# A change to a kernel

A Trainium2 kernel in raw Bass. Each change is traced through the code before it is run; then its result is given, and at the end why.

## The inputs

The reference program's inputs, by name, type and shape:

~~~text
x: float32 [128, 64, 128]
ctx_1024: float32 [128, 64, 128]
itok_BxS_0_4095: int32 [128, 64]
itok_BxS_0_511: int32 [128, 64]
L0_xattn_Wq: float32 [128, 128]
L0_xattn_bq: float32 [128]
L0_xattn_Wk: float32 [128, 128]
L0_xattn_bk: float32 [128]
L0_xattn_Wv: float32 [128, 128]
L0_xattn_bv: float32 [128]
L0_xattn_Wo: float32 [128, 128]
L0_xattn_bo: float32 [128]
L0_ffn_w1: float32 [512, 128]
L0_ffn_b1: float32 [512]
L0_ffn_w2: float32 [128, 512]
L0_ffn_b2: float32 [128]
L1_xattn_Wq: float32 [128, 128]
L1_xattn_bq: float32 [128]
L1_xattn_Wk: float32 [128, 128]
L1_xattn_bk: float32 [128]
L1_xattn_Wv: float32 [128, 128]
L1_xattn_bv: float32 [128]
L1_xattn_Wo: float32 [128, 128]
L1_xattn_bo: float32 [128]
L1_ffn_sim_matrix: float32 [128, 16]
L1_ffn_gates: float32 [16]
L1_ffn_q_proj: float32 [16, 128, 128]
L1_ffn_k_proj: float32 [16, 128, 128]
L1_ffn_v_proj: float32 [16, 128, 128]
L1_ffn_o_proj: float32 [16, 128, 128]
L2_xattn_Wq: float32 [128, 128]
L2_xattn_Wkv: float32 [16, 128]
L2_xattn_Wc: float32 [128, 128]
L2_ffn_attn_nw: float32 [128]
L2_ffn_attn_nb: float32 [128]
L2_ffn_wg: float32 [128, 8]
L2_ffn_inter_w: float32 [8, 128, 512]
L2_ffn_inter_b: float32 [8, 512]
L2_ffn_output_w: float32 [8, 512, 128]
L2_ffn_output_b: float32 [8, 128]
L2_ffn_res_inter_w: float32 [128, 512]
L2_ffn_res_inter_b: float32 [512]
L2_ffn_res_output_w: float32 [512, 128]
L2_ffn_res_output_b: float32 [128]
L2_ffn_res_coef: float32 [128, 2]
L3_xattn_kv_pos_ids: int32 [64]
L3_xattn_Wq: float32 [128, 128]
L3_xattn_Wkv: float32 [128, 256]
L3_xattn_Wo: float32 [128, 128]
L3_ffn_W_in: float32 [128, 512]
L3_ffn_b_in: float32 [512]
L3_ffn_W_out: float32 [512, 128]
L3_ffn_b_out: float32 [128]
~~~

## The kernel

This version passes the check below. Parts that the changes do not touch are left out, as marked.

~~~python
from contextlib import ExitStack
from collections import namedtuple
import concourse.bass as bass
import numpy as np
from concourse import mybir
ALU = mybir.AluOpType
ACT = mybir.ActivationFunctionType
AX_X = mybir.AxisListType.X
F32 = mybir.dt.float32
BF16 = mybir.dt.bfloat16
I32 = mybir.dt.int32
P = 128
D = 128
S = 64
H = 16
HD = D // H
TG = 4
GT = TG * P
# ... lines 19 to 24 left out
LN_EPS = 1e-5
NEG = -1e30
ROUND = 12582912.0
# ... lines 28 to 32 left out
class Chain:
    def __init__(self, eng, sem, i=None, per=0):
        self.eng, self.sem, self.i, self.per, self.n = eng, sem, i, per, 0
    def did(self, ins):
        ins.then_inc(self.sem, 1)
        self.n += 1
        return self.n
    def wait(self, n=None):
        n = self.n if n is None else n
        self.eng.wait_ge(self.sem, n if self.i is None else self.per * self.i + n)
    def close(self):
        assert self.i is None or self.per == self.n, f"a round has {self.n} steps, not {self.per}"
def wait(eng, sem, value):
    if not isinstance(value, int) or value > 0:
        eng.wait_ge(sem, value)
def settle(eng, k):
    eng.sem_inc(k.settled, 1)
def pipeline(eng, count, parts, unroll=2, behind=2):
# ... lines 51 to 71 left out
def sems(nc, ctx, phase, names):
    s = namedtuple("Semaphores", names)(*(nc.alloc_semaphore(f"{phase}_{n}") for n in names.split()))
    def give_back():
        nc.clear_and_free_semaphores(list(s))
        nc.all_engine_barrier()
    ctx.callback(give_back)
    return s
# ... lines 79 to 81 left out
def finish_stats_dve(dve, k, s):
    dve.tensor_scalar(k.rstd[:, :], k.mv[:, :, 1], LN_EPS, None, ALU.add).then_inc(s.var_ready, 1)
    dve.wait_ge(s.std_ready, 1)
    dve.reciprocal(k.rstd[:, :], k.rstd[:, :]).then_inc(s.rstd_ready, 1)
    dve.wait_ge(s.rstd_ready, 1)
def layernorm(dve, k, h, g):
    for j in range(TG):
        t = TG * g + j
        last = dve.tensor_scalar(h[:, j, :], k.x[:, t, :], k.mv[:, t, 0:1], k.rstd[:, bass.ds(t, 1)],
                                 ALU.subtract, ALU.mult)
    return last
# ... lines 93 to 123 left out
    chain = Chain(dve, s.stats_chain, g, tiles)
# ... lines 125 to 151 left out
def phase_start(nc, k):
    with ExitStack() as ctx:
        PIECES = 4
        TP = k.NT // PIECES
# ... lines 156 to 158 left out
        block = ctx.enter_context(nc.Block())
        @block.sync
        def _(sp):
            x = k.dram["x"].rearrange("(t p) c -> p t c", p=P)
            for n in range(PIECES):
                sp.dma_start(k.x[:, TP * n:TP * n + TP, :], x[:, TP * n:TP * n + TP, :]).then_inc(loaded[n], 16)
            sp.dma_start(k.consts[:, :], k.dram["consts"]).then_inc(s.consts, 16)
        @block.gpsimd
        def _(pool):
            pool.memset(k.pad[:, :], 0.0).then_inc(k.started, 1)
# ... lines 169 to 187 left out
def phase_l0_attention(nc, k):
    d = k.dram
    with ExitStack() as ctx:
        def sb(name, shape, dt=F32):
            return ctx.enter_context(nc.sbuf_tensor(f"l0a_{name}", shape, dt))
# ... lines 193 to 196 left out
        bias = sb("bias", [P, 3 * D])
# ... lines 198 to 218 left out
        block = ctx.enter_context(nc.Block())
        @block.sync
        def _(sp):
            for n, name in enumerate(("L0_xattn_Wq", "L0_xattn_Wk", "L0_xattn_Wv", "L0_xattn_Wo")):
                sp.dma_start(w[:, n, :], d[name]).then_inc(s.weights, 16)
            sp.dma_start(bias[:, :], d["L0_xattn_bqko"]).then_inc(s.weights, 16)
            sp.dma_start(bv[:, :], d["L0_xattn_bv"]).then_inc(s.weights, 16)
            def load(g, m):
                wait(sp, s.v_psum, g - 1)
                wait(sp, s.ctx_loaded, 16 * g)
                sp.dma_start(ctxT[:, m, :], d["ctxT"][:, bass.ds(g * GT, GT)]).then_inc(s.ctx_loaded, 16)
            pipeline(sp, k.NG, [(0, load)])
        @block.tensor
        def _(pe):
# ... lines 233 to 237 left out
            def turn(g, m):
# ... lines 239 to 291 left out
        def _(act):
# ... lines 293 to 295 left out
            def norm(g, m):
                wait(act, s.hT_psum, g)
                settle(act, k)
                for j in range(TG):
                    t = TG * g + j
                    last = act.activation(h[:, j, :], k.x[:, bass.ds(t, 1), :], ACT.Identity, bias=shift[:, bass.ds(t, 1)],
                                          scale=k.rstd[:, bass.ds(t, 1)])
# ... lines 303 to 326 left out
        def _(pool):
            def copy_mv(g, m):
                pool.wait_ge(s.stats_ready, g + 1)
                settle(pool, k)
                pool.tensor_copy(k.mv[:, bass.ds(TG * g, TG), :], k.mvn[:, 0]).then_inc(s.mv_copied, 1)
            pipeline(pool, k.NG, [(3, copy_mv)])
# ... lines 333 to 398 left out
def phase_l0_ffn(nc, k):
    d = k.dram
    FC = F0 // P
    RING4 = 4
    with ExitStack() as ctx:
        def sb(name, shape, dt=F32):
            return ctx.enter_context(nc.sbuf_tensor(f"l0f_{name}", shape, dt))
# ... lines 406 to 433 left out
        AMAX, R, STEP, LEVELS, BACK, MEAN, POWER, FACTOR = range(8)
        block = ctx.enter_context(nc.Block())
# ... lines 436 to 450 left out
        def _(pe):
# ... lines 452 to 463 left out
            def up(g, m):
# ... lines 465 to 487 left out
        def _(act):
# ... lines 489 to 497 left out
            def gelu(g, m):
# ... lines 499 to 510 left out
            def scale(g, m):
# ... lines 512 to 547 left out
        def _(dve):
# ... lines 549 to 566 left out
            def levels(chain, scal, mean):
                amax, r, step, levels = (scal[:, n, :] for n in (AMAX, R, STEP, LEVELS))
                chain.wait(chain.did(dve.tensor_tensor(amax, amax, r, ALU.mult)))
                chain.wait(chain.did(dve.tensor_scalar(amax, amax, 1e-5, None, ALU.max)))
                chain.did(dve.tensor_scalar(step, amax, mean, 1.0 / 127.0, ALU.mult, ALU.mult))
                chain.wait(chain.did(dve.reciprocal(levels, amax)))
                chain.wait(chain.did(dve.tensor_scalar(levels, levels, 127.0, None, ALU.mult)))
# ... lines 574 to 627 left out
def attention_core(nc, k, name, r, softmax_scale, wo_name, mask=None, bo=None):
    assert k.NT % TG == 0
    with ExitStack() as ctx:
        def sb(n, shape, dt=F32):
            return ctx.enter_context(nc.sbuf_tensor(f"{name}_{n}", shape, dt))
# ... lines 633 to 639 left out
        top = sb("top", [P, 16])
# ... lines 641 to 645 left out
        block = ctx.enter_context(nc.Block())
        scores = k.banks[:, 0:4, 0:4 * S].rearrange("p a (b n) -> p a b n", n=S)
        oT_psum, sum_psum = ps[6][:, 0:P], ps[6][:, P:2 * P]
        y_psum = ps[7].rearrange("p (t c) -> p t c", c=D)
        @block.sync
        def _(sp):
            sp.dma_start(wo[:, :], k.dram[wo_name]).then_inc(s.weights, 16)
            sp.dma_start(orow[:, :], k.dram[bo or "zero_row"]).then_inc(s.weights, 16)
# ... lines 654 to 691 left out
        def _(pe):
# ... lines 693 to 709 left out
            def turn(t, j):
# ... lines 711 to 740 left out
        def _(act):
            def copy_pT(t, j):
                act.wait_ge(s.pT_psum, t + 1)
                wait(act, s.o_psum, t - 1)
                act.copy(pT[:, j % 2].rearrange("p a n -> p (a n)"), k.banks[:, 4:6, :].rearrange("p a n -> p (a n)")).then_inc(s.pT_ready, 1)
            def exp(t, j):
                act.wait_ge(s.centred, t + 1)
                all_heads = prob[:, j % 2].rearrange("p a n -> p (a n)")
                act.activation(all_heads, all_heads, ACT.Exp, scale=softmax_scale).then_inc(s.exp_ready, 1)
            pipeline(act, k.NT, [(2, copy_pT), (1, exp)], unroll=TG)
# ... lines 751 to 790 left out
def residents(nc, k, ctx, name, segments=None):
# ... lines 792 to 806 left out
class AttentionCore:
    def __init__(self, nc, k, ctx, s, name, softmax_scale, bias=None, v_pairs=H // 2):
        def sb(n, shape, dt=F32):
            return ctx.enter_context(nc.sbuf_tensor(f"{name}_{n}", shape, dt))
        self.k, self.s, self.scale, self.bias, self.v_pairs = k, s, softmax_scale, bias, v_pairs
# ... lines 812 to 815 left out
        self.top = sb("top", [P, H])
# ... lines 817 to 825 left out
        self.y_psum = ps[5].rearrange("p (t c) -> p t c", c=D)
# ... lines 827 to 847 left out
    def turn(self, pe, t, r):
# ... lines 849 to 881 left out
        act.activation(all_heads, all_heads, ACT.Exp, scale=self.scale).then_inc(s.exp_ready, 1)
# ... lines 883 to 909 left out
        chain = Chain(dve, s.stats_chain, tile, 1)
# ... lines 911 to 942 left out
        def sb(name, shape, dt=F32):
            return ctx.enter_context(nc.sbuf_tensor(f"l1a_{name}", shape, dt))
        s = sems(nc, ctx, "l1a", CORE_SEMS + "var_ready std_ready rstd_ready bk_ready cleared ctx_loaded hT_psum hT_ready q_psum k_psum v_psum row_psum row_ready")
        orow = sb("orow", [P, D])
        core = AttentionCore(nc, k, ctx, s, "l1a", float(HD) ** -0.5, orow[:, :])
# ... lines 948 to 956 left out
        block = ctx.enter_context(nc.Block())
# ... lines 958 to 971 left out
        def _(pool):
            core.clear_v(pool, s.cleared)
            pool.wait_ge(s.row_ready, 1)
            pipeline(pool, k.NT, [(8, lambda t, r: core.copy_mv(pool, t, r)), (1, lambda t, r: core.add_bias(pool, t, r))],
                     unroll=RING, behind=8)
# ... lines 977 to 1080 left out
def phase_l1_ffn(nc, k):
# ... lines 1082 to 1085 left out
    with ExitStack() as ctx:
        def sb(name, shape, dt=F32):
            return ctx.enter_context(nc.sbuf_tensor(f"l1f_{name}", shape, dt))
# ... lines 1089 to 1118 left out
        block = ctx.enter_context(nc.Block())
# ... lines 1120 to 1137 left out
        def _(pool):
            pipeline(pool, k.NG, [(2, lambda g, m: xb_pool(pool, k, s, g, m)),
                                  (3, lambda g, m: x_copy_pool(pool, k, s, g, m))])
        @block.tensor
        def _(pe):
            pe.wait_ge(s.weights, 16 * 6)
            pe.wait_ge(s.w_chain, 1)
            pe.matmul(h_bank[:, 0:E], k.ones, sim[:, 1, :], start=True, stop=True).then_inc(s.sim_sums, 1)
            pe.wait_ge(s.sim_root, 1)
            def turn(g):
                pe.wait_ge(s.h_ready, g + 1)
                wait(pe, s.rw_ready, g)
                four_transposes(pe, k, h_bank, h).then_inc(s.hT_psum, 1)
# ... lines 1151 to 1187 left out
            def out(g, e):
# ... lines 1189 to 1191 left out
                pe.matmul(out_bank, w[:, 3, e, :], ae[:, e % NB, :], start=(e == 0), stop=(e == E - 1)).then_inc(s.y_psum, 1)
            def turn_y(g):
                pe.wait_ge(s.yT_ready, g + 1)
                wait(pe, s.xn_ready, g)
# ... lines 1196 to 1219 left out
        def _(act):
# ... lines 1221 to 1226 left out
            def copy_hT(g, m):
                act.wait_ge(s.hT_psum, g + 1)
# ... lines 1229 to 1245 left out
            def exp(g):
                act.wait_ge(s.c_ready, g + 1)
                act.activation(prob[:, :, :], prob[:, :, :], ACT.Exp, scale=float(D) ** -0.5).then_inc(s.exp_ready, 1)
# ... lines 1249 to 1255 left out
            def copy_yT(g):
                act.wait_ge(s.y_psum, E * (g + 1))
# ... lines 1258 to 1277 left out
        def _(dve):
# ... lines 1279 to 1286 left out
            chain.wait(chain.did(dve.tensor_tensor(rnorm[:, :], k.rstd[:, :], k.rstd[:, :], ALU.mult)))
            chain.wait(chain.did(dve.tensor_tensor(rnorm[:, :], rnorm[:, :], k.mv[:, :, 1], ALU.mult)))
            dve.tensor_scalar(rnorm[:, :], rnorm[:, :], float(D), 1e-12, ALU.mult, ALU.add).then_inc(s.norm_var, 1)
            dve.wait_ge(s.sim_root, 1)
            chain.wait(chain.did(dve.reciprocal(sim[:, 1, :], sim[:, 1, :])))
# ... lines 1292 to 1297 left out
            def norm(g):
                wait(dve, s.hT_psum, g)
                layernorm(dve, k, h, g).then_inc(s.h_ready, 1)
            def gate(g, chain, part):
# ... lines 1302 to 1312 left out
                elif part == 3:
# ... lines 1314 to 1319 left out
                    dve.tensor_tensor(shifted, shifted, wide(first_top), ALU.subtract).then_inc(s.shift_ready, 1)
# ... lines 1321 to 1338 left out
            def weigh_ao(g, m, e):
                if e == 0:
                    dve.wait_ge(s.ao_ready, g + 1)
                wait(dve, s.y_psum, E * g + e - NB + 1)
                dve.tensor_tensor(ae[:, e % NB, :], aoT[:, m, :], rwb[:, m, e, :], ALU.mult).then_inc(s.ae_ready, 1)
            def centre(g):
                dve.wait_ge(s.score_psum, g + 1)
                sc = att_bank.rearrange("p (t n) -> p t n", n=P)
                dve.tensor_reduce(c1[:, 0, :], sc, AX_X, ALU.max).then_inc(s.c_chain, 1)
# ... lines 1348 to 1351 left out
            def normalise(g):
                dve.wait_ge(s.exp_ready, g + 1)
                dve.tensor_reduce(c1[:, 1, :], prob[:, :, :], AX_X, ALU.add).then_inc(s.c_chain, 1)
                dve.wait_ge(s.c_chain, 3 * g + 2)
                dve.reciprocal(c1[:, 2, :], c1[:, 1, :]).then_inc(s.c_chain, 1)
# ... lines 1357 to 1359 left out
            def new_x(g, m):
                dve.wait_ge(s.yt_psum, g + 1)
                def add(xn):
                    dve.tensor_tensor(xn, k.xb[:, m], y_bank.rearrange("p (t c) -> p t c", c=D), ALU.add).then_inc(s.xn_ready, 1)
# ... lines 1364 to 1383 left out
def phase_l2_attention(nc, k):
    with ExitStack() as ctx:
        def sb(name, shape, dt=F32):
            return ctx.enter_context(nc.sbuf_tensor(f"l2c_{name}", shape, dt))
        s = sems(nc, ctx, "l2a", CORE_SEMS + "var_ready std_ready rstd_ready cleared shift_ready ctx_loaded h_ready hT_psum hT_ready "
                 "q_psum q_copied choice_psum hot_chain hot_ready kvw_ready hotT_psum hotT_ready k_psum v_psum v_copied")
        core = AttentionCore(nc, k, ctx, s, "l2a", float(HD) ** -0.5, v_pairs=2)
# ... lines 1391 to 1400 left out
        top = sb("top", [P, TG])
# ... lines 1402 to 1409 left out
        block = ctx.enter_context(nc.Block())
# ... lines 1411 to 1413 left out
        def _(sp):
            for dst, name in ((wq, "L2_xattn_WqT"), (wkv, "L2_xattn_WkvT"), (core.wo, "L2_xattn_WcT")):
                sp.dma_start(dst[:, :], k.dram[name]).then_inc(s.weights, 16)
            def load(g, u):
                wait(sp, s.kvw_ready, TG * (g - 1))
                wait(sp, s.ctx_loaded, 16 * g)
                sp.dma_start(ctxT[:, u, :], k.dram["ctxT"][:, bass.ds(g * GT, GT)]).then_inc(s.ctx_loaded, 16)
            pipeline(sp, k.NG, [(0, load)])
        @block.gpsimd
        def _(pool):
            pool.memset(hot[:, :, :].rearrange("p t n -> p (t n)"), 0.0).then_inc(s.cleared, 1)
            core.clear_v(pool, s.cleared)
            def keep_q(at, u):
                pool.wait_ge(s.q_copied, at + TG)
                wait(pool, s.score_psum, at - TG)
                pool.tensor_copy(core.qT[:, u, :], q[:, u, :]).then_inc(s.q_ready, TG)
            pipeline(pool, k.NT, [(16, lambda t, r: core.copy_mv(pool, t, r)), (9, at_group(keep_q))], unroll=RING, behind=8)
        @block.tensor
        def _(pe):
            pe.wait_ge(s.weights, WEIGHTS)
            pe.wait_ge(s.cleared, 2)
            def turn(at, u):
                pe.wait_ge(s.h_ready, at + TG)
                wait(pe, s.k_ready, at - TG)
                four_transposes(pe, k, q_bank, h).then_inc(s.hT_psum, TG)
# ... lines 1439 to 1475 left out
        def _(act):
            finish_stats_act(act, k, s)
            act.wait_ge(s.shift_ready, 1)
            def norm(at, u):
                wait(act, s.hT_psum, at)
                settle(act, k)
                for n in range(TG):
                    last = act.activation(h[:, n, :], k.x[:, bass.ds(at + n, 1), :], ACT.Identity, bias=shift[:, bass.ds(at + n, 1)],
                                          scale=k.rstd[:, bass.ds(at + n, 1)])
                last.then_inc(s.h_ready, TG)
            def copy_hT(at, u):
                act.wait_ge(s.hT_psum, at + TG)
# ... lines 1488 to 1494 left out
            def copy_kvw(at, u):
# ... lines 1496 to 1498 left out
                act.copy(kw[:, :, :, :], kvw[:, :, 0:HD].unsqueeze(2).to_broadcast([P, TG, H, HD])).then_inc(s.kvw_ready, TG)
# ... lines 1500 to 1558 left out
def l3_projections(nc, k, r):
    NP = k.NT + 1
    with ExitStack() as ctx:
        def sb(name, shape, dt=F32):
            return ctx.enter_context(nc.sbuf_tensor(f"l3p_{name}", shape, dt))
        s = sems(nc, ctx, "l3p", "var_ready std_ready rstd_ready weights t_chain angles_ready trig_ready table_ready ctx_loaded "
# ... lines 1565 to 1582 left out
        block = ctx.enter_context(nc.Block())
        @block.sync
        def _(sp):
            for dst, name in ((wq, "L3_xattn_Wq2"), (wk, "L3_xattn_Wk2"), (wv, "L3_xattn_Wv"), (posi, "positions"), (segi, "segments")):
                sp.dma_start(dst[:, :], k.dram[name]).then_inc(s.weights, 16)
            def load(g, m):
                wait(sp, s.v_psum, g - 1)
                wait(sp, s.ctx_loaded, 48 * g)
                group = k.dram["ctxT"][:, bass.ds(g * GT, GT)]
                sp.dma_start(ctxT[:, m, :], group).then_inc(s.ctx_loaded, 16)
                for copy in range(2):
                    sp.dma_start(ctx2[:, m, :, copy, :], group.rearrange("c (q n) -> c q n", n=S)).then_inc(s.ctx_loaded, 16)
            pipeline(sp, k.NG, [(0, load)])
        @block.tensor
        def _(pe):
            pe.wait_ge(s.weights, 16 * 5)
            def turn(g, m):
                pe.wait_ge(s.h_ready, g + 1)
                wait(pe, s.hT_ready, g)
                wait(pe, s.q_stored, g - 2)
                four_transposes(pe, k, ps[0], h).then_inc(s.hT_psum, 1)
            def both(bank, lhsT, w):
                for j in range(TG):
                    last = pe.matmul(ps[bank + j // 2][:, 2 * D * (j % 2):2 * D * (j % 2) + 2 * D], lhsT[:, P * j:P * j + P], w[:, :],
                                     start=True, stop=True)
                return last
            def project(g, m):
                pe.wait_ge(s.ctx_loaded, 48 * (g + 1))
                wait(pe, s.k_roped, g)
                both(4, ctxT[:, m], wk).then_inc(s.k_psum, 1)
                pe.wait_ge(s.hT_ready, g + 1)
                wait(pe, s.q_roped, g)
                both(2, hT[:, m], wq).then_inc(s.q_psum, 1)
# ... lines 1616 to 1628 left out
            pipeline(pe, k.NG, [(0, turn), (2, turn_k), (2, turn_q), (1, project)])
        @block.scalar
        def _(act):
# ... lines 1632 to 1635 left out
            def copy_hT(g, m):
                act.wait_ge(s.hT_psum, g + 1)
                wait(act, s.q_psum, g - 1)
                act.copy(hT[:, m, :], ps[0]).then_inc(s.hT_ready, 1)
            def store_k(g, m):
                act.wait_ge(s.kT_psum, g + 1)
                settle(act, k)
                act.copy(r.kT[:, bass.ds(GT * g, GT)], ps[1]).then_inc(s.k_stored, 1)
            def store_q(g, m):
                act.wait_ge(s.qT_psum, g + 1)
                settle(act, k)
# ... lines 1647 to 1649 left out
        def _(dve):
            finish_stats_dve(dve, k, s)
            dve.wait_ge(s.weights, 16 * 5)
            chain = Chain(dve, s.t_chain)
# ... lines 1654 to 1659 left out
            go(dve.tensor_tensor(sin, pos[:, :].unsqueeze(2).to_broadcast([P, NP, HALF]), k.frequency.unsqueeze(1).to_broadcast([P, NP, HALF]), ALU.mult))
            go(dve.tensor_scalar(turns[:, 0], sin, 1 / (2 * np.pi), ROUND, ALU.mult, ALU.add))
            go(dve.tensor_scalar(turns[:, 0], turns[:, 0], ROUND, None, ALU.subtract))
# ... lines 1663 to 1670 left out
            for half in range(2):
                dims = slice(HALF * half, HALF * half + HALF)
# ... lines 1673 to 1675 left out
            def norm(g, m):
                wait(dve, s.hT_psum, g)
                layernorm(dve, k, h, g).then_inc(s.h_ready, 1)
            def rope(out, bank, cos, sin, chain, done):
                for b in range(2):
                    tiles = slice(2 * b, 2 * b + 2)
# ... lines 1682 to 1688 left out
            def rope_k(g, m):
# ... lines 1690 to 1692 left out
                chain = Chain(dve, s.k_chain, g, 8)
                rope(kr, 4, *(lambda j, a=a: table[:, a, k.NT, :].unsqueeze(1).to_broadcast([P, H, HD]) for a in range(2)),
                     chain, s.k_roped)
                chain.close()
            def rope_q(g, m):
# ... lines 1698 to 1700 left out
                chain = Chain(dve, s.q_chain, g, 8)
                rope(qr, 2, *(lambda j, a=a: table[:, a, bass.ds(TG * g + j, 1), :].to_broadcast([P, H, HD]) for a in range(2)),
                     chain, s.q_roped)
                chain.close()
# ... lines 1705 to 1708 left out
def l3_masks(nc, k, r, masks):
    with ExitStack() as ctx:
        s = sems(nc, ctx, "l3m", "chain")
        away = ctx.enter_context(nc.sbuf_tensor("l3m_away", [P, k.NT, S], F32))
        far = ctx.enter_context(nc.sbuf_tensor("l3m_far", [P, k.NT, S], F32))
        block = ctx.enter_context(nc.Block())
        @block.vector
        def _(dve):
            chain = Chain(dve, s.chain)
            chain.wait(chain.did(dve.tensor_tensor(away[:, :, :], k.count64.unsqueeze(1).to_broadcast([P, k.NT, S]),
                                                   r.segments[:, :].unsqueeze(2).to_broadcast([P, k.NT, S]), ALU.subtract)))
            chain.wait(chain.did(dve.tensor_scalar(far[:, :, :], away[:, :, :], float(-LOOKBACK), NEG, ALU.is_lt, ALU.mult)))
            chain.wait(chain.did(dve.tensor_scalar(away[:, :, :], away[:, :, :], 0.0, NEG, ALU.is_gt, ALU.mult)))
            chain.wait(chain.did(dve.tensor_tensor(masks[:, :, :], away[:, :, :], far[:, :, :], ALU.add)))
def phase_l3_attention(nc, k):
    with ExitStack() as ctx:
# ... lines 1725 to 1730 left out
        def copy(pool, t, par, used):
            wait(pool, used, t - 1)
            settle(pool, k)
            pool.tensor_copy(mask_b[:, par], masks[:, bass.ds(t, 1), :]).then_inc(ready, 1)
        def rhs(pe, t, par):
            pe.wait_ge(ready, t + 1)
            return mask_b[:, par].unsqueeze(1).to_broadcast([P, 4, S])
        attention_core(nc, k, "l3a", r, float(HD) ** -0.5, "L3_xattn_Wo", Mask(rhs=rhs, copy=copy))
W_MOST = 127.0
A_MOST = 32767.0
def phase_l3_ffn(nc, k):
    FC = F0 // P
    with ExitStack() as ctx:
        def sb(name, shape, dt=F32):
            return ctx.enter_context(nc.sbuf_tensor(f"l3f_{name}", shape, dt))
        w = namedtuple("L3Ffn", "in_T win wout scale b_in b_out most inv hidden")(
            in_T=sb("in_T", [P, FC, D]), win=sb("win", [P, FC, P], BF16), wout=sb("wout", [P, FC, D]),
            scale=sb("scale", [P, 4, FC]), b_in=sb("b_in", [P, FC]), b_out=sb("b_out", [P, D]),
            most=sb("most", [P, 4]), inv=sb("inv", [P, 4]), hidden=sb("hidden", [P, FC, k.NT * P]))
        l3_ffn_scales(nc, k, w)
        l3_ffn_up(nc, k, w)
        l3_ffn_down(nc, k, w)
def most_of_all(pool, s, w, n):
    pool.wait_ge(s.most_ready, 1)
    pool.partition_all_reduce(w.inv[:, n:n + 1], w.most[:, n:n + 1], P, bass.bass_isa.ReduceOp.max).then_inc(s.all_ready, 1)
def activation_scale(dve, chain, w, n):
    chain.wait(chain.did(dve.tensor_scalar(w.inv[:, n:n + 1], w.inv[:, n:n + 1], 1e-8, None, ALU.max)))
    chain.wait(chain.did(dve.reciprocal(w.most[:, n:n + 1], w.inv[:, n:n + 1])))
    chain.did(dve.tensor_scalar(w.most[:, n:n + 1], w.most[:, n:n + 1], A_MOST, None, ALU.mult))
# ... lines 1760 to 1769 stand in the diff
            for dst, name in ((w.in_T, "L3_ffn_W_inT"), (w.wout, "L3_ffn_W_out")):
                sp.dma_start(dst[:, :, :].rearrange("p a b -> p (a b)"), k.dram[name]).then_inc(s.weights, 16)
            for dst, name in ((w.b_in, "L3_ffn_b_in"), (w.b_out, "L3_ffn_b_out")):
                sp.dma_start(dst[:, :], k.dram[name]).then_inc(s.weights, 16)
        @block.tensor
        def _(pe):
            pe.wait_ge(s.win_ready, 1)
            for c in range(FC):
                last = pe.transpose(k.psum[0][:, P * c:P * c + P], w.in_T[:, c, :], k.ident)
            last.then_inc(s.win_psum, 1)
        @block.scalar
        def _(act):
            finish_stats_act(act, k, s)
            act.wait_ge(s.win_psum, 1)
            act.copy(w.win[:, :, :].rearrange("p a b -> p (a b)"), k.psum[0])
        @block.gpsimd
        def _(pool):
# ... lines 1787 to 1797 stand in the diff
                amax, scale = w.scale[:, 2 * n, :], w.scale[:, 2 * n + 1, :]
                go(dve.tensor_reduce(amax, whole, AX_X, ALU.max, apply_absolute_value=True))
                go(dve.tensor_scalar(amax, amax, 1e-8, None, ALU.max))
                go(dve.reciprocal(scale, amax))
                chain.did(dve.tensor_scalar(scale, scale, W_MOST, None, ALU.mult))
                go(dve.tensor_scalar(amax, amax, 1.0 / W_MOST, None, ALU.mult))
                go(dve.tensor_tensor(whole, whole, wide(scale), ALU.mult))
                go(dve.tensor_scalar(whole, whole, ROUND, ROUND, ALU.add, ALU.subtract))
                if n == 0:
                    dve.tensor_scalar(whole, whole, W_MOST, -W_MOST - 1, ALU.min, ALU.max).then_inc(s.win_ready, 1)
# ... lines 1808 to 1835 stand in the diff
        def _(pe):
            def turn(g, m):
                pe.wait_ge(s.h_ready, g + 1)
                wait(pe, s.split_ready, g - 1)
                four_transposes(pe, k, ps[m], h[:, m]).then_inc(s.hT_psum, 1)
            def up(g, m):
                pe.wait_ge(s.split_ready, g + 1)
                wait(pe, s.f_ready, g)
                for c in range(FC):
# ... lines 1845 to 1851 stand in the diff
            def split(g, m):
                act.wait_ge(s.hT_psum, g + 1)
                wait(act, s.f_psum, g - 1)
                act.copy(high[:, m, :], ps[m]).then_inc(s.high_ready, 1)
            def gelu(g, m):
                act.wait_ge(s.f_psum, g + 1)
                settle(act, k)
                for c in range(FC):
# ... lines 1860 to 1866 stand in the diff
        @block.vector
        def _(dve):
# ... lines 1869 to 1904 stand in the diff
        @block.gpsimd
        def _(pool):
            def store(g, m):
                pool.wait_ge(s.xn_ready, g + 1)
                wait(pool, s.stored, 16 * g)
                settle(pool, k)
                pool.dma_start(out[:, bass.ds(TG * g, TG), :], k.xn[:, m]).then_inc(s.stored, 16)
            pipeline(pool, k.NG, [(1, lambda g, m: xb_pool(pool, k, s, g, m, w.b_out)), (2, store)])
            pool.wait_ge(s.stored, 16 * k.NG)
        @block.tensor
        def _(pe):
            def down(g, m):
                pe.wait_ge(s.f_ready, g + 1)
                wait(pe, s.xn_ready, g - 1)
                for j in range(TG):
                    for c in range(FC):
                        last = pe.matmul(ps[m][:, D * j:D * j + D], f[:, m, c, P * j:P * j + P], w.wout[:, c, :],
# ... lines 1922 to 1938 stand in the diff
                wait(dve, s.stored, 16 * (g - 1))
                dve.scalar_tensor_tensor(out=k.xn[:, m], in0=ps[m].rearrange("p (t c) -> p t c", c=D), scalar=w.inv[:, 1:2],
                                         in1=k.xb[:, m], op0=ALU.mult, op1=ALU.add).then_inc(s.xn_ready, 1)
            pipeline(dve, k.NG, [(0, quantise), (1, new_x)])
EXPERTS = 8
def phase_l2_ffn(nc, k):
    FC = F0 // P
    with ExitStack() as ctx:
        def sb(name, shape, dt=F32):
            return ctx.enter_context(nc.sbuf_tensor(f"l2f_{name}", shape, dt))
        set_cols = F0 + FC * D + FC + D
        w = namedtuple("L2Ffn", "cap slots set_cols sets gate back nw nb sent answers")(
            cap=k.cap, slots=EXPERTS * k.cap, set_cols=set_cols, sets=sb("sets", [P, 2, set_cols]),
            gate=sb("gate", [P, k.NT]), back=sb("back", [P, k.NT], I32),
            nw=sb("nw", [P, 1]), nb=sb("nb", [P, 1]), sent=k.sent,
            answers=nc.dram_tensor("l2f_answers", (EXPERTS * k.cap, D), F32, kind="Internal").ap())
# ... lines 1955 to 1957 left out
def l2_ffn_gate(nc, k, w):
    FC = F0 // P
    N = EXPERTS + 2
    RING4 = 4
    with ExitStack() as ctx:
        def sb(name, shape, dt=F32):
            return ctx.enter_context(nc.sbuf_tensor(f"l2g_{name}", shape, dt))
        s = sems(nc, ctx, "l2g", "var_ready std_ready rstd_ready weights sets norm_chain norm_var norm_std h_ready aT_psum aT_ready "
                 "logit_psum g_chain shift_ready gate_exp hot_ready run_ready count_psum slot_chain slots_ready sent0 sent1 sent2 sent3 "
                 "f_psum f_ready y_psum xn_ready stats_chain stats_ready mv_copied consts_ready")
# ... lines 1968 to 1973 left out
        both = sb("both", [P, k.NT])
        gain = sb("gain", [P, k.NT])
# ... lines 1976 to 1992 left out
        block = ctx.enter_context(nc.Block())
        @block.sync
        def _(sp):
            for dst, name in ((wg, "L2_ffn_wg_coef"), (b1, "L2_ffn_res_inter_b"), (b2, "L2_ffn_res_output_b_x4"),
                              (w.nw, "L2_ffn_attn_nw"), (w.nb, "L2_ffn_attn_nb")):
                sp.dma_start(dst[:, :], k.dram[name]).then_inc(s.weights, 16)
            for dst, name in ((w1, "L2_ffn_res_inter_w"), (w2, "L2_ffn_res_output_w")):
                sp.dma_start(dst[:, :, :].rearrange("p a b -> p (a b)"), k.dram[name]).then_inc(s.weights, 16)
            for n in range(2):
                sp.dma_start(w.sets[:, n, :], k.dram["L2_ffn_expert_sets"][P * n:P * n + P, :]).then_inc(s.sets, 16)
            sp.wait_ge(s.sets, 16 * 2)
        @block.gpsimd
        def _(pool):
# ... lines 2006 to 2008 left out
            def scatter(g, m):
                pool.wait_ge(s.slots_ready, g + 1)
                settle(pool, k)
# ... lines 2012 to 2014 left out
            def copy_mv(g, m):
                pool.wait_ge(s.stats_ready, g + 1)
                settle(pool, k)
                pool.tensor_copy(k.mv[:, bass.ds(TG * g, TG), :], k.mvn[:, m % 2]).then_inc(s.mv_copied, 1)
# ... lines 2019 to 2022 left out
        def _(pe):
            pe.wait_ge(s.weights, 16 * 7)
            pe.wait_ge(s.consts_ready, 2)
            def turn(g, m):
                pe.wait_ge(s.h_ready, g + 1)
                wait(pe, s.aT_ready, g)
                four_transposes(pe, k, a_bank, h[:, m]).then_inc(s.aT_psum, 1)
            def up(g, m):
# ... lines 2031 to 2035 left out
                wait(pe, s.f_ready, g)
                for c in range(FC):
                    last = pe.matmul(up_banks[c], w1[:, c, :], aT[:, m % 2, :], start=True, stop=True)
                last.then_inc(s.f_psum, 1)
            def down(g, m):
                pe.wait_ge(s.f_ready, g + 1)
                wait(pe, s.xn_ready, g)
# ... lines 2043 to 2047 left out
                last.then_inc(s.y_psum, 1)
            def count(g, m):
# ... lines 2050 to 2061 left out
                pe.matmul(count_bank[:, 0:TG * E], ones[:, :], tiles[:, TG:TG + 1, :].to_broadcast([P, TG, E]),
                          start=False, stop=True, skip_group_check=True).then_inc(s.count_psum, 1)
            pipeline(pe, k.NG, [(2, up), (1, turn), (3, down), (2, count)], unroll=RING4)
        @block.scalar
        def _(act):
            finish_stats_act(act, k, s)
            act.wait_ge(s.norm_var, 1)
            act.activation(both[:, :], both[:, :], ACT.Sqrt).then_inc(s.norm_std, 1)
            act.wait_ge(s.weights, 16 * 7)
            def scale(g, m):
                act.wait_ge(s.aT_psum, g + 1)
                wait(act, s.f_psum, g - 1)
                act.activation(aT[:, m % 2, :], a_bank, ACT.Identity, bias=w.nb[:, 0:1], scale=w.nw[:, 0:1]).then_inc(s.aT_ready, 1)
# ... lines 2075 to 2078 left out
            def gelu(g, m):
                act.wait_ge(s.f_psum, g + 1)
                wait(act, s.y_psum, g - 1)
                for c in range(FC):
                    last = act.activation(f[:, m % 2, c, :], up_banks[c], ACT.Gelu_apprx_tanh, bias=b1[:, c:c + 1])
                last.then_inc(s.f_ready, 1)
            pipeline(act, k.NG, [(2, exp), (2, gelu), (1, scale)], unroll=RING4)
        @block.vector
        def _(dve):
            finish_stats_dve(dve, k, s)
            chain = Chain(dve, s.norm_chain)
            go = lambda ins: chain.wait(chain.did(ins))
            go(dve.tensor_tensor(both[:, :], k.rstd[:, :], k.rstd[:, :], ALU.mult))
            go(dve.tensor_tensor(both[:, :], both[:, :], k.mv[:, :, 1], ALU.mult))
            dve.tensor_scalar(both[:, :], both[:, :], 1e-12, None, ALU.add).then_inc(s.norm_var, 1)
# ... lines 2094 to 2102 left out
            def norm(g, m):
# ... lines 2104 to 2108 left out
                last.then_inc(s.h_ready, 1)
# ... lines 2110 to 2115 left out
            def shift(g, m):
# ... lines 2117 to 2126 left out
                dve.tensor_tensor(G[:, :, groups[1][0]], lg[:, :, groups[1][0]], wide(V(1), 2), ALU.subtract).then_inc(s.shift_ready, 1)
            def gate(g, m):
# ... lines 2129 to 2145 left out
                chain.wait(chain.did(dve.tensor_reduce(V(3), scratch, AX_X, ALU.min)))
# ... lines 2147 to 2176 left out
            def new_x(g, m):
                chain = Chain(dve, s.stats_chain, g, TG)
                dve.wait_ge(s.y_psum, g + 1)
# ... lines 2180 to 2182 left out
                last.then_inc(s.xn_ready, 1)
                dve.wait_ge(s.xn_ready, g + 1)
# ... lines 2185 to 2195 left out
def l2_ffn_experts(nc, k, w):
    FC = F0 // P
# ... lines 2198 to 2200 left out
    with ExitStack() as ctx:
        def sb(name, shape, dt=F32):
            return ctx.enter_context(nc.sbuf_tensor(f"l2e_{name}", shape, dt))
        s = sems(nc, ctx, "l2e", "sets rows_loaded rT_psum rT_ready f_psum f_ready y_psum y_ready stored")
# ... lines 2205 to 2214 left out
        block = ctx.enter_context(nc.Block())
# ... lines 2216 to 2219 left out
        def _(sp):
            def load(n, m):
                wait(sp, s.rT_psum, n - 1)
                wait(sp, s.rows_loaded, 16 * n)
                sp.dma_start(rows[:, m % 2], w.sent[bass.ds(C * n, C), :].rearrange("(t p) c -> p t c", p=P)).then_inc(s.rows_loaded, 16)
            pipeline(sp, items, [(0, load)], unroll=2 * per)
        @block.tensor
        def _(pe):
            def turn(n, m):
# ... lines 2229 to 2233 left out
            def up(n, m):
                pe.wait_ge(s.rT_ready, n + 1)
                wait(pe, s.sets, (n - m % per) * (16 // per) - 16)
                wait(pe, s.f_ready, n)
                for c in range(FC):
                    last = pe.matmul(ps[4 + c][:, 0:C], w1[:, expert(m), P * c:P * c + P], rT[:, m % 2, :], start=True, stop=True)
                last.then_inc(s.f_psum, 1)
            def down(n, m):
                pe.wait_ge(s.f_ready, n + 1)
# ... lines 2243 to 2247 left out
                last.then_inc(s.y_psum, 1)
            pipeline(pe, items, [(1, up), (0, turn), (2, down)], unroll=2 * per, behind=2 * per)
        @block.scalar
        def _(act):
            def scale(n, m):
                act.wait_ge(s.rT_psum, n + 1)
                wait(act, s.f_psum, n - 1)
                act.activation(rT[:, m % 2, :], ps[0][:, 0:C], ACT.Identity, bias=w.nb[:, 0:1], scale=w.nw[:, 0:1]).then_inc(s.rT_ready, 1)
            def gelu(n, m):
                act.wait_ge(s.f_psum, n + 1)
                wait(act, s.y_psum, n - 1)
                for c in range(FC):
                    last = act.activation(f[:, m % 2, c, :], ps[4 + c][:, 0:C], ACT.Gelu_apprx_tanh, bias=b1[:, expert(m), c:c + 1])
                last.then_inc(s.f_ready, 1)
            pipeline(act, items, [(1, gelu), (0, scale)], unroll=2 * per)
        @block.vector
        def _(dve):
            def bias(n, m):
                dve.wait_ge(s.y_psum, n + 1)
                wait(dve, s.stored, 16 * (n - 1))
                dve.tensor_tensor(y[:, m % 2], ps[2 + m % 2][:, 0:CT * D].rearrange("p (t c) -> p t c", c=D),
                                  b2[:, expert(m), :].unsqueeze(1).to_broadcast([P, CT, D]), ALU.add).then_inc(s.y_ready, 1)
            pipeline(dve, items, [(2, bias)], unroll=2 * per)
        @block.gpsimd
        def _(pool):
# ... lines 2273 to 2278 left out
            def store(n, m):
                pool.wait_ge(s.y_ready, n + 1)
                wait(pool, s.stored, 16 * n)
                settle(pool, k)
                pool.dma_start(w.answers[bass.ds(C * n, C), :].rearrange("(t p) c -> p t c", p=P), y[:, m % 2]).then_inc(s.stored, 16)
            pipeline(pool, items, [(0, load_set), (2, store)], unroll=2 * per, behind=2 * per)
            pool.wait_ge(s.stored, 16 * items)
def l2_ffn_gather(nc, k, w):
    RING4 = 4
    with ExitStack() as ctx:
        s = sems(nc, ctx, "l2h", "got0 got1 got2 got3 x_chain bn_ready")
# ... lines 2290 to 2292 left out
        block = ctx.enter_context(nc.Block())
        @block.gpsimd
        def _(pool):
            for g in range(k.NG):
                if g >= RING4:
                    pool.wait_ge(gathered[g % RING4], 16 * TG * (g // RING4))
                for j in range(TG):
                    t = TG * g + j
                    pool.indirect_dma_start(out=rows[:, t, :], out_offset=None, in_=w.answers,
                                            in_offset=bass.IndirectOffsetOnAxis(ap=w.back[:, t:t + 1], axis=0))\
                        .then_inc(gathered[g % RING4], 16)
# ... lines 2304 to 2351 left out
def build_program(nc, dram, tokens):
    NT = tokens // P
    with ExitStack() as ctx:
        k = Core()
        k.dram, k.NT, k.NG = dram, NT, NT // TG
        k.x = ctx.enter_context(nc.sbuf_tensor("x", [P, NT, D], F32))
        k.mv = ctx.enter_context(nc.sbuf_tensor("mean_var", [P, NT, 2], F32))
        k.rstd = ctx.enter_context(nc.sbuf_tensor("rstd", [P, NT], F32))
# ... lines 2360 to 2364 left out
        k.pad2 = ctx.enter_context(nc.sbuf_tensor("pad2", [P, 1], F32))
        k.pad = ctx.enter_context(nc.sbuf_tensor("pad", [P, 1], F32))
# ... lines 2367 to 2382 left out
        k.before = constant("before")
# ... lines 2384 to 2477 left out
~~~

## The check

Each version is built for the chip and then run in the instruction-level simulator with its race detector on. The run must end, and the outputs must be finite and agree with the reference within bounds. A version can fail by a data race, a semaphore race, a deadlock, NaN or inf, wrong values, a read of memory that it has not written, or a refusal by the build. The simulator fills memory that was never written with NaN and refuses most reads of bytes that still belong to an earlier tile.

## Change 1, to the kernel above

~~~diff
--- before.py
+++ after.py
@@ -1760,10 +1760,11 @@
     chain.wait(chain.did(dve.tensor_scalar(w.inv[:, n:n + 1], w.inv[:, n:n + 1], 1.0 / A_MOST, None, ALU.mult)))
 def l3_ffn_scales(nc, k, w):
     FC = F0 // P
+    PIECES = 4
+    TP = k.NT // PIECES
     with ExitStack() as ctx:
-        s = sems(nc, ctx, "l3s", "var_ready std_ready rstd_ready weights w_chain win_ready win_psum h_chain most_ready all_ready")
-        h = ctx.enter_context(nc.sbuf_tensor("l3s_h", [P, 2, TG, D], F32))
-        top = ctx.enter_context(nc.sbuf_tensor("l3s_top", [P, 2], F32))
+        s = sems(nc, ctx, "l3s", "var_ready std_ready rstd_ready weights w_chain ends_chain win_ready win_psum most_ready all_ready")
+        ends = ctx.enter_context(nc.sbuf_tensor("l3s_ends", [P, 2, k.NT], F32))
         block = ctx.enter_context(nc.Block())
         @block.sync
         def _(sp):
@@ -1787,11 +1788,25 @@
             most_of_all(pool, s, w, 0)
         @block.vector
         def _(dve):
-            finish_stats_dve(dve, k, s)
+            dve.tensor_scalar(k.rstd[:, :], k.mv[:, :, 1], LN_EPS, None, ALU.add).then_inc(s.var_ready, 1)
+            for n in range(PIECES):
+                piece = slice(TP * n, TP * n + TP)
+                dve.tensor_reduce(ends[:, 0, piece], k.x[:, piece, :], AX_X, ALU.max).then_inc(s.ends_chain, 1)
+                dve.tensor_reduce(ends[:, 1, piece], k.x[:, piece, :], AX_X, ALU.min).then_inc(s.ends_chain, 1)
+            dve.wait_ge(s.std_ready, 1)
+            dve.reciprocal(k.rstd[:, :], k.rstd[:, :]).then_inc(s.rstd_ready, 1)
+            both = lambda ap: ap.unsqueeze(1).to_broadcast([P, 2, k.NT])
+            dve.wait_ge(s.ends_chain, 2 * PIECES)
+            dve.tensor_tensor(ends[:, :, :], ends[:, :, :], both(k.mv[:, :, 0]), ALU.subtract).then_inc(s.ends_chain, 1)
+            dve.wait_ge(s.ends_chain, 2 * PIECES + 1)
+            dve.wait_ge(s.rstd_ready, 1)
+            dve.tensor_tensor(ends[:, :, :], ends[:, :, :], both(k.rstd[:, :]), ALU.mult).then_inc(s.ends_chain, 1)
+            dve.wait_ge(s.ends_chain, 2 * PIECES + 2)
+            dve.tensor_reduce(w.most[:, 0:1], ends[:, :, :].rearrange("p a t -> p (a t)"), AX_X, ALU.max,
+                              apply_absolute_value=True).then_inc(s.most_ready, 1)
             chain = Chain(dve, s.w_chain)
             go = lambda ins: chain.wait(chain.did(ins))
             dve.wait_ge(s.weights, 16 * 4)
-            go(dve.memset(w.most[:, :], 0.0))
             for n, m in enumerate((w.in_T, w.wout)):
                 whole = m[:, :, :]
                 wide = lambda ap: ap.unsqueeze(2).to_broadcast([P, FC, D])
@@ -1808,28 +1823,18 @@
                 else:
                     go(dve.tensor_scalar(whole, whole, W_MOST, -W_MOST - 1, ALU.min, ALU.max))
                     go(dve.tensor_tensor(whole, whole, wide(amax), ALU.mult))
-            def largest(g, m):
-                chain = Chain(dve, s.h_chain, g, 3)
-                wait(dve, s.h_chain, 3 * (g - 1))
-                chain.did(layernorm(dve, k, h[:, m], g))
-                chain.wait()
-                chain.wait(chain.did(dve.tensor_reduce(top[:, m:m + 1], h[:, m].rearrange("p t c -> p (t c)"), AX_X, ALU.max,
-                                                       apply_absolute_value=True)))
-                chain.did(dve.tensor_tensor(w.most[:, 0:1], w.most[:, 0:1], top[:, m:m + 1], ALU.max))
-                chain.wait()
-                chain.close()
-            pipeline(dve, k.NG, [(0, largest)])
-            dve.sem_inc(s.most_ready, 1)
 def l3_ffn_up(nc, k, w):
     FC = F0 // P
     with ExitStack() as ctx:
         def sb(name, shape, dt=F32):
             return ctx.enter_context(nc.sbuf_tensor(f"l3u_{name}", shape, dt))
-        s = sems(nc, ctx, "l3u", "scale_chain scale_ready h_chain h_ready hT_psum high_ready split_ready f_psum f_ready f_chain most_ready all_ready")
+        s = sems(nc, ctx, "l3u", "scale_chain scale_ready h_chain h_ready hT_psum high_ready split_ready f_psum f_ready tops_ready "
+                 "most_ready all_ready")
         h = sb("h", [P, 2, TG, D])
         high = sb("high", [P, 2, GT], BF16)
         low = sb("low", [P, 2, GT], BF16)
-        top = sb("top", [P, 2])
+        gain = sb("gain", [P, k.NT])
+        tops = sb("tops", [P, k.NG])
         ps = k.psum
         block = ctx.enter_context(nc.Block())
         @block.tensor
@@ -1845,7 +1850,7 @@
                     pe.matmul(ps[4 + c], w.win[:, c, :], high[:, m, :], start=True, stop=False)
                     last = pe.matmul(ps[4 + c], w.win[:, c, :], low[:, m, :], start=False, stop=True)
                 last.then_inc(s.f_psum, 1)
-            pipeline(pe, k.NG, [(0, turn), (1, up)])
+            pipeline(pe, k.NG, [(1, up), (0, turn)])
         @block.scalar
         def _(act):
             act.wait_ge(s.scale_ready, 1)
@@ -1860,7 +1865,7 @@
                     last = act.activation(w.hidden[:, c, bass.ds(GT * g, GT)], ps[4 + c], ACT.Gelu,
                                           bias=w.b_in[:, c:c + 1], scale=w.scale[:, 0, c:c + 1])
                 last.then_inc(s.f_ready, 1)
-            pipeline(act, k.NG, [(0, split), (1, gelu)])
+            pipeline(act, k.NG, [(1, gelu), (0, split)])
         @block.gpsimd
         def _(pool):
             most_of_all(pool, s, w, 1)
@@ -1869,36 +1874,36 @@
             chain = Chain(dve, s.scale_chain)
             activation_scale(dve, chain, w, 0)
             dve.tensor_scalar(w.scale[:, 0, :], w.scale[:, 0, :], w.inv[:, 0:1], None, ALU.mult).then_inc(s.scale_ready, 1)
-            def quantise(g, m):
-                chain = Chain(dve, s.h_chain, g, 3)
-                wait(dve, s.hT_psum, g - 1)
-                chain.did(layernorm(dve, k, h[:, m], g))
-                chain.wait()
-                chain.wait(chain.did(dve.tensor_scalar(h[:, m], h[:, m], w.most[:, 0:1], None, ALU.mult)))
-                chain.wait(chain.did(dve.tensor_scalar(h[:, m], h[:, m], ROUND, ROUND, ALU.add, ALU.subtract)))
-                dve.tensor_scalar(h[:, m], h[:, m], A_MOST, -A_MOST - 1, ALU.min, ALU.max).then_inc(s.h_ready, 1)
-                chain.close()
+            chain.wait(chain.did(dve.tensor_scalar(gain[:, :], k.rstd[:, :], w.most[:, 0:1], None, ALU.mult)))
             def lower(g, m):
                 dve.wait_ge(s.high_ready, g + 1)
                 dve.tensor_tensor(low[:, m, :], ps[m], high[:, m, :], ALU.subtract).then_inc(s.split_ready, 1)
+            def quantise(g, m):
+                chain = Chain(dve, s.h_chain, g, TG)
+                wait(dve, s.hT_psum, g - 1)
+                for j in range(TG):
+                    t = TG * g + j
+                    chain.did(dve.tensor_scalar(h[:, m, j, :], k.x[:, bass.ds(t, 1), :], k.mv[:, bass.ds(t, 1), 0], gain[:, bass.ds(t, 1)],
+                                                ALU.subtract, ALU.mult))
+                chain.wait()
+                dve.tensor_scalar(h[:, m], h[:, m], ROUND, ROUND, ALU.add, ALU.subtract).then_inc(s.h_ready, 1)
+                chain.close()
             def largest(g, m):
                 dve.wait_ge(s.f_ready, g + 1)
-                wait(dve, s.f_chain, 2 * (g - 1))
                 dve.tensor_copy(k.pad2[:, :], k.pad[:, :])
-                dve.tensor_reduce(top[:, m:m + 1], w.hidden[:, :, bass.ds(GT * g, GT)], mybir.AxisListType.XY, ALU.max,
-                                  apply_absolute_value=True).then_inc(s.f_chain, 1)
-                dve.wait_ge(s.f_chain, 2 * g + 1)
-                dve.tensor_tensor(w.most[:, 1:2], w.most[:, 1:2], top[:, m:m + 1], ALU.max).then_inc(s.f_chain, 1)
-                dve.wait_ge(s.f_chain, 2 * g + 2)
-            pipeline(dve, k.NG, [(0, quantise), (0, lower), (2, largest)])
-            dve.sem_inc(s.most_ready, 1)
+                dve.tensor_reduce(tops[:, bass.ds(g, 1)], w.hidden[:, :, bass.ds(GT * g, GT)], mybir.AxisListType.XY, ALU.max,
+                                  apply_absolute_value=True).then_inc(s.tops_ready, 1)
+            pipeline(dve, k.NG, [(1, lower), (0, quantise), (2, largest)])
+            dve.wait_ge(s.tops_ready, k.NG)
+            dve.tensor_reduce(w.most[:, 1:2], tops[:, :], AX_X, ALU.max).then_inc(s.most_ready, 1)
 def l3_ffn_down(nc, k, w):
     FC = F0 // P
     with ExitStack() as ctx:
         def sb(name, shape, dt=F32):
             return ctx.enter_context(nc.sbuf_tensor(f"l3d_{name}", shape, dt))
-        s = sems(nc, ctx, "l3d", "scale_chain f_chain f_ready y_psum xb_ready xn_ready stored")
+        s = sems(nc, ctx, "l3d", "scale_chain scale_ready rounded f_ready y_psum xb_ready xn_ready stored")
         f = sb("f", [P, 2, FC, GT])
+        half_up = sb("half_up", [P, 1])
         ps = k.psum
         out = k.dram["out"].rearrange("(t p) c -> p t c", p=P)
         block = ctx.enter_context(nc.Block())
@@ -1922,17 +1927,23 @@
                                          start=(c == 0), stop=(c == FC - 1))
                 last.then_inc(s.y_psum, 1)
             pipeline(pe, k.NG, [(0, down)])
+        @block.scalar
+        def _(act):
+            act.wait_ge(s.scale_ready, 1)
+            def levels(g, m):
+                wait(act, s.y_psum, g - 1)
+                settle(act, k)
+                act.activation(f[:, m], w.hidden[:, :, bass.ds(GT * g, GT)], ACT.Identity, bias=half_up[:, 0:1],
+                               scale=w.most[:, 1:2]).then_inc(s.rounded, 1)
+            pipeline(act, k.NG, [(0, levels)])
         @block.vector
         def _(dve):
             chain = Chain(dve, s.scale_chain)
             activation_scale(dve, chain, w, 1)
+            dve.memset(half_up[:, :], ROUND).then_inc(s.scale_ready, 1)
             def quantise(g, m):
-                chain = Chain(dve, s.f_chain, g, 2)
-                wait(dve, s.y_psum, g - 1)
-                chain.wait(chain.did(dve.tensor_scalar(f[:, m], w.hidden[:, :, bass.ds(GT * g, GT)], w.most[:, 1:2], ROUND, ALU.mult, ALU.add)))
-                chain.wait(chain.did(dve.tensor_scalar(f[:, m], f[:, m], ROUND, A_MOST, ALU.subtract, ALU.min)))
-                dve.tensor_scalar(f[:, m], f[:, m], -A_MOST - 1, None, ALU.max).then_inc(s.f_ready, 1)
-                chain.close()
+                dve.wait_ge(s.rounded, g + 1)
+                dve.tensor_scalar(f[:, m], f[:, m], ROUND, None, ALU.subtract).then_inc(s.f_ready, 1)
             def new_x(g, m):
                 dve.wait_ge(s.y_psum, g + 1)
                 dve.wait_ge(s.xb_ready, g + 1)
~~~

### Trace

1. Hunks in order.
 - Scales, head: `h` and `top` go; `ends` [P,2,NT] and the semaphore `ends_chain` arrive; `h_chain` leaves `l3s`.
 - Scales, DVE: `finish_stats_dve` is written out, with eight reduces of `k.x` between its halves. Two `tensor_tensor` and one reduce then write `w.most[:, 0:1]`. The memset of `w.most` goes.
 - Scales, tail: `largest` and its `sem_inc` go.
 - Up, head: `f_chain` and `top` go; `tops_ready`, `gain` [P,NT] and `tops` [P,NG] arrive.
 - Up, PE and ACT: the part order is swapped.
 - Up, DVE: `gain` is computed, `quantise` is rewritten without the clamp, `largest` writes `tops`, and one final reduce writes `w.most[:, 1:2]`.
 - Down: `scale_ready`, `rounded` and `half_up` arrive, along with an ACT block `levels`; DVE `quantise` becomes one subtract without clamps.

2. Scales, rstd handover. DVE writes `rstd` and increments `var_ready`. The reduces that follow read `k.x` and write `ends`, touching neither `rstd` nor `mv`. DVE waits `std_ready` 1 before `reciprocal`, as the old helper did. The helper's final `wait_ge(s.rstd_ready, 1)` has moved down. Is `rstd` read before it? The first `tensor_tensor` reads `ends` and `k.mv[:, :, 0]` only; the second, which reads `rstd`, follows the moved wait. Ordered.

3. Scales, `ends_chain` by number. Four pieces give 2·4 = 8 increments. Wait 8 covers all slices, because NT is a multiple of TG=4 and TP·4 = NT. The subtract makes 9 and is waited as `2*PIECES + 1`; the multiply makes 10 and is waited as `+ 2`. The reduce then reads `ends`. Every increment comes from DVE, and each wait requires the full count issued so far, so no other increment can meet it.

4. Is the value the same maximum? Over a row, the largest |x−mean| is reached at the row's maximum or minimum. `rstd` is positive, so scaling keeps that. The final reduce takes absolute values over 2·NT elements. Shapes: `k.mv[:, :, 0]` is [P,NT], unsqueezed to [P,1,NT] and broadcast to [P,2,NT], matching `ends`. The two SBUF inputs both start at partition 0, so the quadrant hang that the Trainium skill's VectorE page describes does not arise.

5. `w.most` without its memset. Who reads column 0 first? `most_of_all(pool, s, w, 0)` does, after `most_ready` 1, which is now attached to the reduce that writes it. Column 1 is first read by `most_of_all(..., 1)` in up, after the increment on the final reduce of `tops`. Columns 2 and 3 have no printed reader. The removed `sem_inc` has its replacement in both phases, and each wait asks for 1.

6. Up, `gain`. `activation_scale` ends with a `chain.did` on `w.most` without a wait, then `chain.wait(chain.did(inv...))`, whose count includes both. `gain` therefore reads a finished `w.most[:, 0:1]`. `rstd` is from the previous phase. `gain` has its own `chain.wait(chain.did(...))` before the first `quantise`. The scalar-pointer form is fp32 [P,1], legal on DVE.

7. Up, `quantise` by trips. For g=0 the four `tensor_scalar` raise `h_chain` to 4, and `chain.wait()` asks 4·0+4 = 4. For g=5: 4·5+4 = 24. `close` needs per 4 == n 4, which holds. The rounding instruction runs after all four slices. Reuse of `h[:, m]` at g=2 waits `hT_psum` 1, which is turn(0), its reader. The operands `k.mv[:, bass.ds(t, 1), 0]` and `gain[:, bass.ds(t, 1)]` are [P,1]. `k.x[:, bass.ds(t, 1), :]` is [P,1,D] against an output [P,D]: does the builder accept this? The ACT norm in l0 and the Pool mask copy use that pairing; for DVE `tensor_scalar` no printed line decides it. Element counts and partitions agree, so it stays a small residual risk.

8. Swapped part order: a cycle? The body of `pipeline` is left out; taking an offset as a lag in trips, trip i gives the following.
 - DVE: lower(i−1), quantise(i), largest(i−2). PE: up(i−1), turn(i). ACT: gelu(i−1), split(i).
 - Trip 0: quantise(0), turn(0), split(0) run in a line.
 - Trip 1: lower(1−1) needs `high_ready` 1 from split(0), done. up(0) needs `split_ready` 1, from lower(0). gelu(0) needs `f_psum` 1. quantise(1), turn(1) and split(1) follow.
 - Trip 5: lower(4) needs split(4) of trip 4; up(4) needs lower(4) and `f_ready` 4 from gelu(3) in trip 4; gelu(4) needs up(4); largest(3) needs gelu(3).
 - Last: trip NG+1 holds only largest(NG−1), needing `f_ready` NG from trip NG.
 Every dependency points to an earlier trip, or forward along DVE, PE, ACT in the same one. No cycle.

9. Buffer reuse under the new order. turn(g) overwrites `ps[m]` after `split_ready` g−1, hence after lower(g−2), which itself followed split(g−2). split(g) overwrites `high[:, m]` after `f_psum` g−1, meaning up(g−2). lower(g) writes `low[:, m]` after split(g), so after up(g−2) too. up(g) overwrites `ps[4 + c]` after `f_ready` g. These guards do not depend on the order within a trip. PSUM engines are apart: split then lower on one bank are separated by `high_ready`.

10. `largest` now ends with no wait. Each g writes its own column of `tops`, so there is no reuse. The last wait is NG, which needs every increment, and only then is `tops` read. What of `k.pad2`, written each time? In steady trips a `chain.wait()` of `quantise` lies between two copies. In the tail, copies NG−2 and NG−1 have only the `f_ready` wait between them: two writes of identical data by one engine, with no read printed. The Trainium skill calls the VectorE queue strict FIFO and warns about same-engine read-after-write; this is write-after-write on the same lanes, from an instruction with a long reduce in between. A detector flag is conceivable but weak.

11. Down, ACT. `scale_ready` is attached to the memset of `half_up`, issued after `activation_scale`'s last wait, so both `half_up` and `w.most[:, 1:2]` are finished. levels(g) waits `y_psum` g−1: for g=2 that is down(0), which had waited `f_ready` 1 and thus quantise(0). It overwrites `f[:, 0]` safely. quantise(g) waits `rounded` g+1, fed only by ACT. down(g) waits `f_ready` g+1. In trip 0 levels(0), quantise(0), down(0) run; new_x(0) comes after quantise(1), which needs only levels(1) with value 0. No cycle. No removed semaphore keeps a printed user.

12. Values. ACT computes scale·x + bias in fp32; adding 12582912 rounds to an integer as before, and the subtract recovers it. Are the clamps needed? Scale is 32767 over the global maximum, so a product exceeds 32767 by a few thousandths at most and rounds to 32767. The same holds for `gain`, where reassociation shifts rare ties by one level in 32767. The SBUF change is a net saving in scales and small elsewhere.

13. Weighing. No certain fault was met. The riskiest new access is ACT writing `f[:, m]` while PE and DVE use the other half; `wait(act, s.y_psum, g - 1)` closes it. Residual doubts are the [P,1,D] operand and the tail copies into `pad2`. The forecast is that the version passes.

Verdict before the run: it passes the check (chance of passing: 84 in 100).

### Result

The version failed with a data race.

~~~text
RaceCondition: Single-core race (core 0)
WRITE(pad2) without proper synchronization with prior op WRITE(pad2) which is DVE instruction #5308, but this WRITE is only synchronized with DVE instructions through #5307.
Prior Instruction I-20476 : DVE TensorCopy wait:S[l3u_f_ready]>=R[DVE_tmp_20288] out=[dt.float32@pad2_set:[[1, 128], [1, 1]]] in=[dt.float32@pad_set:[[1, 128], [1, 1]]] 
Current Instruction I-20493 : DVE TensorCopy wait:S[l3u_f_ready]>=15 out=[dt.float32@pad2_set:[[1, 128], [1, 1]]] in=[dt.float32@pad_set:[[1, 128], [1, 1]]] 
~~~

## Trying a fix

Step 10 raised this fault: the two writes of `pad2`, DVE #5308 and the copy waiting `l3u_f_ready` >= 15, that is g = 14. DVE is synchronized only through #5307. The removed `f_chain` waits had ordered the copies; `largest` must wait for the preceding round's `tops_ready`.

~~~diff
--- before.py
+++ after.py
@@ -1891,4 +1891,5 @@
             def largest(g, m):
                 dve.wait_ge(s.f_ready, g + 1)
+                wait(dve, s.tops_ready, g)
                 dve.tensor_copy(k.pad2[:, :], k.pad[:, :])
                 dve.tensor_reduce(tops[:, bass.ds(g, 1)], w.hidden[:, :, bass.ds(GT * g, GT)], mybir.AxisListType.XY, ALU.max,
~~~

Before copy g, `tops_ready` >= g covers reduce g−1, which DVE issued after copy g−1, so every pair is ordered, the tail included. Rounds 0 to g−1 give exactly g increments, and the next one follows the wait, so neither a deadlock nor a semaphore race arises. The final wait for `k.NG` is unchanged. The remaining risk is a second fault hidden in the down phase, where `rounded` and `f_ready` now run without a chain, though their buffer guards hold. Chance of passing: 87 in 100.

The patched version passed the check.

The run confirms that a wait on `tops_ready` orders each repeated write of `pad2`; it says nothing of a chip, where the patched version was not run. The patch cures the fault and keeps the change. In steady trips `quantise` already gives this order; in the drain trips the wait is new, and it covers the preceding reduce as well as the copy that the race concerned. "`largest` must wait for the preceding round's `tops_ready`" is too strong: a wait behind the reduce, as before, would also do.

## Why change 1 failed

By the message's rule, queue order on DVE does not order two writes; a completion seen through a semaphore does. Before the change, the wait for `2 * g + 2` stood behind every copy and its reduce. Afterwards only the `chain.wait()` of `quantise` gave that order, and trip NG has none. As far as the printed lines show, a chip would not be harmed: both copies write the same value from `pad`, and no printed line reads `pad2`.

The trace in hindsight. Step 10 reached the right line and let it go: "A detector flag is conceivable but weak". It leaned on FIFO order, identical data and the long reduce between. The kernel pointed the other way: its `Chain` waits separate dependent instructions of one engine, and the removed `f_chain` waits stood before this copy and behind its reduce.

Step 10 also missed a pair. For the tail it named only copies NG−2 and NG−1. By the trace's own step 8, which reads the offsets as lags because the body of `pipeline` is left out, trip NG holds no `quantise`, so copies NG−3 and NG−2 are already bare: the wait of `lower(NG-1)` for `high_ready` covers DVE only through the rounding of `quantise(NG-1)`, issued before copy NG−3. Those copies fit the message if NG is 16 (likely). The pair NG−2 and NG−1 is bare as well: `f_ready` NG follows from `lower(NG-1)`, issued before copy NG−2. The failing run stopped before it; the wait in the patched version orders both pairs.

Step 13 then listed the tail copies as a residual doubt instead of following the waits backwards to the last DVE instruction they cover. Its other doubt, the [P,1,D] operand, also stands in the patched version, which passed.

To carry over. When a change removes a same-engine wait on DVE beside a repeated write to a scratch buffer, find for each pair of writes, the pipeline's drain trips included, the last instruction that the intervening waits cover; equal data and queue order on DVE do not satisfy this race detector.
